# A change to a kernel

A Trainium2 kernel in raw Bass. Each change is traced through the code before it is run; then its result is given, and at the end why.

## The inputs

From the reference program:

~~~python
kernel_name = 'mk_decoder_postln_d2_seqx_r8_881eb0'
~~~

The reference program's inputs, by name, type and shape:

~~~text
x: float32 [4, 512, 128]
ctx_1024: float32 [4, 77, 128]
L0_attn_w_q: float32 [16, 128, 64]
L0_attn_w_k: float32 [16, 128, 64]
L0_attn_w_v: float32 [16, 128, 64]
L0_attn_w_o: float32 [1024, 128]
L0_xattn_wq: float32 [128, 128]
L0_xattn_bq: float32 [128]
L0_xattn_wk: float32 [128, 128]
L0_xattn_bk: float32 [128]
L0_xattn_wv: float32 [128, 128]
L0_xattn_bv: float32 [128]
L0_xattn_wo: float32 [128, 128]
L0_xattn_bo: float32 [128]
L0_ffn_auxfree_bias: float32 [8]
L0_ffn_router_w: float32 [8, 128]
L0_ffn_w1: float32 [8, 128, 128]
L0_ffn_w2: float32 [8, 128, 128]
L1_attn_W_q: float32 [128, 128]
L1_attn_b_q: float32 [128]
L1_attn_W_k: float32 [128, 128]
L1_attn_b_k: float32 [128]
L1_attn_W_v: float32 [128, 128]
L1_attn_b_v: float32 [128]
L1_attn_W_o: float32 [128, 128]
L1_attn_b_o: float32 [128]
L1_xattn_Wq: float32 [128, 1024]
L1_xattn_Wkv: float32 [128, 2048]
L1_xattn_Wo: float32 [1024, 128]
L1_xattn_ln1_w: float32 [128]
L1_xattn_ln1_b: float32 [128]
L1_xattn_ln2_w: float32 [128]
L1_xattn_ln2_b: float32 [128]
L1_ffn_up: float32 [8, 256, 128]
L1_ffn_gate: float32 [8, 256, 128]
L1_ffn_down: float32 [8, 128, 256]
L1_ffn_router: float32 [8, 128]
L1_ffn_w_up_s: float32 [256, 128]
L1_ffn_w_gate_s: float32 [256, 128]
L1_ffn_w_down_s: float32 [128, 256]
~~~

## The kernel

This version passes the check below. Parts that the changes do not touch are left out, as marked.

~~~python
import math
from contextlib import ExitStack
import concourse.bass as bass
from concourse import mybir
F32 = mybir.dt.float32
F32R = mybir.dt.float32r
U32 = mybir.dt.uint32
ALU = mybir.AluOpType
ACT = mybir.ActivationFunctionType
AX = mybir.AxisListType.X
P = 128
BATCH = 4
T = 512
TT = T // P
CTX = 77
HEADS = 16
DH = 64
INNER = HEADS * DH
NC = INNER // P
DB = P // HEADS
EXP = 8
HID = 256
KEYS = T + CTX
KPAD = 592
CTX_K = KPAD - T
PAIRS = HEADS // 2
SLOTS = 5
TILES = HEADS * TT
CPAD = CTX + 1
EPS = 1e-5
TH = T // HEADS
PER_BATCH = {
# ... lines 33 to 39 left out
    "v_mm_E": 10, "v_act_E": 5, "v_dve_E": 5, "ctx_mm_E": 1, "ctx_hi_E": 1, "ctx_lo_E": 1,
    "qk_mm_E": 2 * PAIRS, "qk_hi_E": 2 * PAIRS, "qk_lo_E": 2 * PAIRS, "max_E": TT * PAIRS, "negmax_E": TT * PAIRS,
    "cmax_E": PAIRS, "cneg_E": PAIRS, "negall_E": PAIRS, "mt_E": PAIRS, "mrow_E": PAIRS,
    "score_E": SLOTS * PAIRS, "prob_E": SLOTS * PAIRS, "padd_E": (SLOTS - 1) * PAIRS, "pv_E": SLOTS * PAIRS,
# ... lines 44 to 51 stand in the diff
    "dsum_D": HEADS, "rec_D": 4, "w_D": 3, "v_D": 1, "r_D": 3, "r_last_D": 1, "spread_D": 2, "ov_D": 2, "proj_D": 1,
    "resid_E": 1, "xt_F": 1, "x32_F": 1, "gate_F": 2 * EXP + 2, "gated_F": 2 * EXP + 2, "var_F": 2, "rstd_F": 2, "xn_F": TT,
    "route_F": 1, "up_F": 2 * EXP + 2, "silu_F": 2 * EXP + 2, "h_F": 2 * EXP + 2, "down_F": EXP + 1, "acc_F": EXP + 1,
}
def build(nc, a):
    with ExitStack() as ctx:
# ... lines 58 to 65 left out
        def sigs(tag, names):
            return {n: sig(f"{n}_{tag}") for n in names.split()}
        ps = ctx.enter_context(nc.psum_tensor("ps", [P, 8, 512], F32))
        pair = [ps[:, 2 * i:2 * i + 2, :].rearrange("p b c -> p (b c)") for i in range(3)]
        OB, YB = ps[:, 6, :], ps[:, 7, :]
# ... lines 71 to 75 left out
        plain_w = {n: sb(n, s) for n, s in
                   (("wkB", [P, P]), ("wvB", [P, P]), ("woB", [P, P]),
# ... lines 78 to 80 left out
        bqB, bkB, bD, lnE = sb("bqB", [P, 1]), sb("bkB", [P, 1]), sb("bD", [P, 3]), sb("lnE", [P, 4])
        rows_w = {n: sb(n, [P, w]) for n, w in (("bvB", P), ("boB", P), ("boD", P), ("biasC", EXP))}
        x_in, c_in, cz, cT = sb("x_in", [P, TT, P]), sb("c_in", [P, P]), sb("cz", [P, P]), sb("cT", [P, CTX])
        x0, x1, res, x6 = (sb(n, [P, TT, P]) for n in ("x0", "x1", "res", "x6"))
        keyh, keyl, key32 = sb("keyh", [P, KPAD], F32R), sb("keyl", [P, KPAD], F32R), sb("key32", [P, KPAD])
# ... lines 86 to 89 left out
        negm, sums, rec, diag = (sb(n, [P, TILES]) for n in ("negm", "sums", "rec", "diag"))
# ... lines 91 to 117 left out
        pt = rest[NC - 1:NC - 1 + SLOTS]
# ... lines 119 to 122 left out
        qb_h, qb_l = parts(arena_r, T, T)
        kb_h, kb_l = parts(att_w, HEADS * CPAD, HEADS * CPAD)
        kb = [v.rearrange("p (h j) -> p h j", h=HEADS) for v in (kb_h, kb_l)]
        k32, khB, klB = parts(x0[:].rearrange("p t d -> p (t d)"), CTX, CTX, CTX)
        q32, aoT, xb, *pb = parts(arena, *[T] * 3, *[8 * CTX] * 4, *[8 * P] * 2)
        pb, pbtf = pb[0:4], pb[4:6]
        pb = [v.rearrange("p (h j) -> p h j", h=8) for v in pb]
# ... lines 130 to 134 left out
        ex0, ex1, dg0, dg1, qd, kd, vT, ovT, rr, xd, *rest = parts(arena, 4 * 640, 4 * 640, *[4 * P] * 2, *[T] * 4, 4 * T, *[T] * 5, 2 * T, 2 * T, T, T)
# ... lines 136 to 139 left out
        q_scratch = [nc.dram_tensor(f"q_scratch{n}", [2, DB, quarters, HEADS, P], F32, kind="Internal").ap()
                     for n, quarters in enumerate((1, 3))]
        k_scratch = [nc.dram_tensor(f"k_scratch{n}", [2, DB, quarters, 4, HEADS, TH], F32, kind="Internal").ap()
                     for n, quarters in enumerate((1, 3))]
        w_scratch = nc.dram_tensor("w_scratch", [2, P, 6 * INNER], F32, kind="Internal").ap()
        def weights_spread(u):
# ... lines 146 to 148 left out
            return out, w[:, :, :, None].to_broadcast(shape), tok_eye[:][:, None, None, :].to_broadcast(shape)
# ... lines 150 to 156 left out
        x32_ok = sig("xT_copied")
        xt_mm, xh_ok, xl_ok = sig("xT_product"), sig("xT_hi"), sig("xT_lo")
        key_ok = sig("keys_scaled")
        att_in, next_in = sig("attention_weights_in"), sig("next_weights_in")
        idx_ok = sig("router_logits_copied")
        next_x, x_split, x_split_hi = sig("next_x_loaded"), sig("next_x_split"), sig("next_x_hi")
        PAIR = "qk_mm qk_hi qk_lo max negmax mt mrow score prob padd pv z sum recip norm proj"
        att = {"A": sigs("A", PAIR), "E": sigs("E", PAIR + " v_mm v_act v_dve ctx_mm ctx_hi ctx_lo cmax cneg negall resid")}
# ... lines 165 to 171 stand in the diff
        expert_signals = [*F_.values(), idx_ok]
        split_loads = [(raw[i], a[n]) for i, n in enumerate(split_to)]
        small = ("wkB", "wvB")
        first_loads = [(head_mask[:], a["head_mask"]), (bkB[:], a["bkB"]), (bqB[:], a["bqB"]), (bD[:], a["bD"]), (lnE[:], a["lnE"]),
                       (ident[:], a["ident"]), (tok_eye[:], a["tok_eye"]), (expert_no[:], a["expert_no"])]
        first_loads += [(t[:], a[n].partition_broadcast(P)) for n, t in rows_w.items()]
        first_loads += [(plain_w[n][:], a[n]) for n in small]
        plain_loads = [(t[:], a[n]) for n, t in plain_w.items() if n not in small] + [(spread[:], a["spread"]), (att_wo[:], a["woA"])]
        def batch_inputs(one):
            return [(x_in[:], a["x"][one]), (c_in[0:CTX], a["ctx"][one]), (cT[:], a["cT"][one])]
# ... lines 182 to 186 left out
        def past(signal):
            shift = 1 if signal in head_signals else -1 if signal in expert_signals else 0
            return (batch[0] + shift) * PER_BATCH[signal.name]
# ... lines 190 to 222 left out
        def _(dve):
            nc.vector.memset(key32[:, KEYS:KPAD], 0.0).then_inc(const_ok, 1)
# ... lines 225 to 229 left out
            for i, ((h, l), r) in enumerate(zip(split_to.values(), raw)):
                dve.wait_ge(w_hi, i + 1)
                nc.vector.scalar_tensor_tensor(out=l, in0=r, scalar=DH ** -0.5 if i in (0, 3) else 1.0, in1=h.bitcast(F32),
                                               op0=ALU.mult, op1=ALU.subtract).then_inc(w_lo, 1)
# ... lines 234 to 240 left out
        def _(pe):
# ... lines 242 to 247 left out
            def project(w, p, bank):
                product(ps[:, bank, :], [x[:, P * p:P * p + P] for x in w], (xh, xl)).then_inc(h["qk_mm"], 1)
# ... lines 250 to 277 left out
        def _(act):
            h = next_head
            for n, (dst, bank) in enumerate(((kh[0], 2), (qh[0], 3), (kh[1], 4), (qh[1], 5))):
                act.wait_ge(h["qk_mm"], n + 1)
                nc.scalar.copy(dst, ps[:, bank, :]).then_inc(h["qk_hi"], 1)
            for g in range(2 * TT):
                k, half = divmod(g, 2)
                act.wait_ge(h["v_mm"], g + 1)
                nc.scalar.copy(V[:, k, 512 * half:512 * half + 512], ps[:, g % 2, :]).then_inc(h["v_act"], 1)
            act.wait_ge(h["mt"], 1)
            nc.scalar.copy(mrow, ps[:, 3, :]).then_inc(h["mrow"], 1)
        @block.vector
        def _(dve):
# ... lines 291 to 294 left out
            nc.vector.tensor_tensor(xl, xT_in, xh.bitcast(F32), ALU.subtract).then_inc(x_split, 1)
            for n, (dst, hi, bank) in enumerate(((kl[0], kh[0], 2), (ql[0], qh[0], 3), (kl[1], kh[1], 4), (ql[1], qh[1], 5))):
                dve.wait_ge(h["qk_hi"], n + 1)
                nc.vector.tensor_tensor(dst, ps[:, bank, :], hi.bitcast(F32), ALU.subtract).then_inc(h["qk_lo"], 1)
# ... lines 299 to 307 left out
        def _(sp):
            for b in range(BATCH):
                batch[0] = b
                sp.wait_ge(att["A"]["proj"], past(att["A"]["proj"]) + 1)
                sp.wait_ge(B_["score"], past(B_["score"]) + 2 * TT)
# ... lines 313 to 322 left out
                for i in range(2):
                    sp.dma_start(q_scratch[1][i].rearrange("x u c t -> c x u t"), qk_hl[i][:, P:T]).then_inc(D_["scratch1"], 16)
                sp.wait_ge(D_["zero"], past(D_["zero"]) + 1)
                sp.wait_ge(D_["scratch0"], past(D_["scratch0"]) + 16 * 4)
                for u in range(4):
# ... lines 328 to 332 left out
                    if u >= 2:
                        sp.wait_ge(D_["score"], past(D_["score"]) + 16 * (u - 1))
                    part, at = min(u, 1), max(u - 1, 0)
                    src = q_scratch[part][:, :, at].rearrange("n x c t -> (n x) (c t)")[:, None].to_broadcast([2 * DB, 2, QW])
                    sp.dma_start(qk_parts[u % 2][0:4 * DB].bitcast(F32), src).then_inc(D_[f"qk{u}"], 16)
                    for n in range(2):
                        src = k_scratch[part][:, :, at].rearrange("n x e c t -> x n (e c t)")
                        sp.dma_start(qk_parts[2 + u % 2][2 * DB * n:2 * DB * n + 2 * DB].bitcast(F32), src).then_inc(D_[f"qk{u}"], 16)
# ... lines 341 to 348 left out
                if b + 1 < BATCH:
                    sp.wait_ge(att["E"]["qk_mm"], past(att["E"]["qk_mm"]) + 2 * PAIRS)
                    sp.dma_start(att_w[:].bitcast(F32), w_scratch[0]).then_inc(next_in, 16)
                    sp.wait_ge(att["E"]["proj"], past(att["E"]["proj"]) + 1)
# ... lines 353 to 357 left out
        def _(pool):
# ... lines 359 to 368 left out
            def add_probs(s, nk, p):
                rows = [P] * TT + [CTX]
                for k in range(1, nk):
                    n = (nk - 1) * p + k - 1
                    first = pt[nk * p % SLOTS] if k == 1 else acc[p % 2]
                    pool.wait_ge(s["prob"], past(s["prob"]) + nk * p + k + 1)
# ... lines 375 to 379 left out
                    nc.gpsimd.tensor_tensor(acc[p % 2][0:r], first[0:r], pt[(nk * p + k) % SLOTS][0:r], ALU.add).then_inc(s["padd"], 1)
            for b in range(BATCH):
                batch[0] = b
                for p in range(PAIRS):
# ... lines 384 to 388 left out
                    if p == 3:
                        inverse_roots(b, 0)
                        if b:
                            pool.wait_ge(att["E"]["resid"], past(att["E"]["resid"]))
                        nc.gpsimd.memset(v_m, 0.0).then_inc(B_["vzero"], 1)
                    if p == 4:
                        pool.wait_ge(B_["vzero"], past(B_["vzero"]) + 1)
                        pool.wait_ge(B_["v"], past(B_["v"]) + 1)
                        for l in range(4):
                            ins = nc.gpsimd.tensor_copy(v_m[0:CTX, 4 * l:4 * l + 4, DB * l:DB * l + DB],
                                                        v_b[:, TH * l:TH * l + TH].rearrange("p (g d) -> p g d", g=4))
                        ins.then_inc(B_["vm"], 1)
                pool.wait_ge(att["A"]["qk_mm"], past(att["A"]["qk_mm"]) + 2 * (PAIRS - 2))
                pool.wait_ge(kept_A, 16)
                pool.wait_ge(B_["ksplit"], past(B_["ksplit"]) + 1)
                for x, src in zip(kb, (khB, klB)):
                    nc.gpsimd.memset(x[:, :, CTX:CPAD].bitcast(F32), 0.0)
                    ins = nc.gpsimd.tensor_tensor(x[:, :, 0:CTX], src[:, None, :].to_broadcast([P, HEADS, CTX]),
                                                  head_mask[:][:, :, None].to_broadcast([P, HEADS, CTX]), ALU.mult)
                ins.then_inc(B_["kb"], 1)
                inverse_roots(b, 1)
# ... lines 410 to 416 stand in the diff
                inverse_roots(b, 2)
                pool.wait_ge(C_["gin"], past(C_["gin"]) + 1)
                nc.gpsimd.tensor_tensor(gl[:], euler[:], gl[:], ALU.pow).then_inc(C_["gexp"], 1)
                pool.wait_ge(xn_ok, past(xn_ok) + normed(2))
# ... lines 421 to 423 left out
                nc.gpsimd.tensor_tensor(xd.rearrange("p (t d) -> p t d", t=TT), x0[:],
                                        rows_w["boD"][:][:, None, :].to_broadcast([P, TT, P]), ALU.add).then_inc(D_["resid"], 1)
                for e in range(HEADS):
                    pool.wait_ge(D_["prob"], past(D_["prob"]) + 4 * e + 4)
# ... lines 428 to 430 left out
                    nc.gpsimd.tensor_tensor(dg[e % 2], v, ident[:, None, :].to_broadcast([P, 4, P]), ALU.mult).then_inc(D_["mask"], 1)
                    pool.wait_ge(D_["mask"], past(D_["mask"]) + e + 1)
                    half = dg[e % 2][:, :, 0:P // 2]
                    nc.gpsimd.tensor_tensor(half, half, dg[e % 2][:, :, P // 2:P], ALU.add).then_inc(D_["fold"], 1)
                    if e % 4 == 1 and e > 1:
                        u = (e - 5) // 4
                        c = slice(16 * u, 16 * u + 16)
                        pool.wait_ge(D_["rec"], past(D_["rec"]) + u + 1)
                        nc.gpsimd.tensor_tensor(diag[:, c], diag[:, c], rec[:, c], ALU.mult).then_inc(D_["w"], 1)
                        pool.wait_ge(D_["w"], past(D_["w"]) + u + 1)
                        nc.gpsimd.tensor_tensor(*weights_spread(u), ALU.mult).then_inc(D_["r"], 1)
# ... lines 442 to 451 left out
        def _(pe):
            XT = (xh, xl)
            tok = [slice(P * t, P * t + P) for t in range(TT)]
# ... lines 455 to 457 left out
            def mm(out, lhsT, rhs, start=True, stop=True):
                return pe.matmul(out, lhsT, rhs, start=start, stop=stop, skip_group_check=True)
# ... lines 460 to 466 left out
            def stay_warm(n, bank=0):
                for _ in range(n):
                    mm(ps[:, bank, :], split_w["wqB"][0][:], split_w["w1C"][0][:, 0:512])
            def transpose_x(b, k, src, idle, bank=0):
                stay_warm(idle, bank)
                for t in range(TT):
                    pe.wait_ge(xn_ok, past(xn_ok) + normed(k - 1) + t + 1)
                    ins = pe.transpose(YB[:, tok[t]], src[:, t], ident[:])
                ins.then_inc(xt_mm, 1)
# ... lines 476 to 527 left out
            def attention(b, stage, nk, beside=None):
# ... lines 529 to 531 left out
                def project_k(p):
# ... lines 533 to 535 left out
                    elif p <= 2:
                        pe.wait_ge(B_["v"], past(B_["v"]) + 1)
# ... lines 538 to 558 left out
                def score(p, k):
# ... lines 560 to 563 left out
                    if nk * p + k >= 1:
                        pe.wait_ge(s["prob"], past(s["prob"]) + nk * p + k)
# ... lines 566 to 572 left out
                    ins.then_inc(s["score"], 1)
                def weigh(p, k):
                    pe.wait_ge(s["prob"], past(s["prob"]) + nk * p + k + 1)
# ... lines 576 to 581 left out
                    ins.then_inc(s["pv"], 1)
# ... lines 583 to 593 left out
                def project_chunk(c):
# ... lines 595 to 603 left out
                    pe.wait_ge(s["norm"], past(s["norm"]) + c + 1)
# ... lines 605 to 626 left out
                for p in range(PAIRS):
# ... lines 628 to 661 left out
                    if nk > TT:
                        weigh(p, 2)
                        score(p, 4)
# ... lines 665 to 675 left out
                last = PAIRS - 1
                for c in range(NC - 2):
                    project_chunk(c)
                for k in range(2 if nk == TT else 3, nk):
                    weigh(last, k)
                total(last)
# ... lines 682 to 684 left out
                project_chunk(NC - 1).then_inc(s["proj"], 1)
            def next_values():
                h = next_head
                pe.wait_ge(h["negmax"], past(h["negmax"]) + TT)
# ... lines 689 to 699 stand in the diff
                if b:
                    pe.wait_ge(att["E"]["resid"], past(att["E"]["resid"]))
                mm(ps[:, 4, 0:CTX], plain_w["wkB"][:], cT[:])
                mm(ps[0:CTX, 5, 0:P], cT[:], plain_w["wvB"][:]).then_inc(B_["kv"], 1)
            def small_heads(b):
# ... lines 705 to 711 stand in the diff
                for n in range(2 * TT + 4):
                    if n < 2 * TT:
                        i, half = divmod(n, 2)
                        if n >= 2:
                            pe.wait_ge(s["sub"], past(s["sub"]) + n - 1)
                        for g in (2 * half, 2 * half + 1):
                            at = slice(4 * CPAD * g, 4 * CPAD * (g + 1))
                            ins = mm3(ps[:, g, 0:4 * CPAD], (qb_h[:, tok[i]], qb_l[:, tok[i]]), (kb_h[:, at], kb_l[:, at]))
                        ins.then_inc(s["score"], 1)
                    m = n - 3
# ... lines 722 to 728 stand in the diff
                            for h in range(4):
# ... lines 730 to 735 stand in the diff
                        for l in (2 * half, 2 * half + 1):
                            for g in range(4):
# ... lines 738 to 744 stand in the diff
                ins.then_inc(s["route"], 1)
# ... lines 746 to 751 stand in the diff
                    if e < EXP:
                        if e >= 2:
                            pe.wait_ge(s["act"], past(s["act"]) + e - 1)
                        mm3(ps[:, e % 2, :], cols(split_w["w1C"], slice(P * e, P * e + P)), XT).then_inc(s["up"], 1)
                    if e >= 1:
# ... lines 757 to 760 left out
                        for t in range(TT):
                            ins = mm(ps[:, 2 + d % 3, tok[t]], ht[d % 2][:, 0, tok[t]], plain_w["w2C"][:, d, :])
# ... lines 763 to 765 left out
            def experts_xt():
                if batch[0] < BATCH:
                    pe.wait_ge(xn_ok, past(xn_ok))
                for t in range(TT):
                    if batch[0] == BATCH:
                        pe.wait_ge(xn_ok, past(xn_ok) - TT + t + 1)
                    ins = pe.transpose(OB[:, tok[t]], x6[:, t], ident[:])
                ins.then_inc(F_["xt"], 1)
            def gate(j, bank):
                e, c = divmod(j, 2)
                mm(ps[:, bank, :], plain_w["gateF"][:, e, P * c:P * c + P], key32[:, 0:T]).then_inc(F_["gate"], 1)
            def up(j, bank):
                e, c = divmod(j, 2)
                mm(ps[:, bank, :], plain_w["upF"][:, e, P * c:P * c + P], key32[:, 0:T]).then_inc(F_["up"], 1)
# ... lines 780 to 794 left out
            def diagonal_attention(b, experts):
# ... lines 796 to 813 left out
                for n in range(TILES):
# ... lines 815 to 818 left out
                    if n >= 5:
                        pe.wait_ge(s["prob"], past(s["prob"]) + n - 4)
                    mm(ps[:, n % 5, :], ks[u % 2][:, e % 4, 4 * i:4 * i + 4, :].rearrange("p c t -> p (c t)"),
                       qs[u % 2][:, :, TH * (e % 4):TH * (e % 4) + TH]).then_inc(s["score"], 1)
# ... lines 823 to 832 left out
                pe.wait_ge(s["prob"], past(s["prob"]) + TILES - 4)
                pe.wait_ge(s["r"], past(s["r"]) + 3)
                for u in range(TT):
                    if u == TT - 1:
                        pe.wait_ge(s["r_last"], past(s["r_last"]) + 1)
                    for i in range(4):
                        ins = mm(ps[:, 4 if u < TT - 1 else 0, tok[u]], spread[:, i, :], rr[:, i, tok[u]], start=i == 0, stop=i == 3)
                    if u >= TT - 2:
                        ins.then_inc(s["spread"], 1)
                for t in range(TT):
                    pe.wait_ge(s["ov"], past(s["ov"]) + (1 if t < TT - 1 else 2))
                    ins = mm(ps[:, 1, tok[t]], ovT[:, tok[t]], plain_w["woD"][:])
                ins.then_inc(s["proj"], 1)
# ... lines 846 to 859 left out
                        d = (j - 3) // 2
                        if d >= 2:
                            pe.wait_ge(s["acc"], past(s["acc"]) + d - 1)
                        down(d, 4 + d % 2)
# ... lines 864 to 870 stand in the diff
                diagonal_attention(b, b > 0)
                stay_warm(14, 5)
                pe.wait_ge(xn_ok, past(xn_ok) + normed(0))
                pe.transpose(OB[:, 0:CTX], cz[0:CTX, :], ident[0:CTX, 0:CTX]).then_inc(xt_mm, 1)
                transpose_x(b, 4, x0, 0, 5)
# ... lines 876 to 878 left out
            stay_warm(22)
# ... lines 880 to 882 left out
        def _(act):
            rows = [P] * TT + [CTX]
            def x_hi(b, j, src=None):
                if src is None:
                    act.wait_ge(xt_mm, past(xt_mm) + j)
                    nc.scalar.copy(xh, YB).then_inc(xh_ok, 1)
                else:
                    nc.scalar.copy(keyh[:, 0:src.shape[1]], src).then_inc(xh_ok, 1)
            def head_hi(h, dst, bank, n):
                act.wait_ge(h["qk_mm"], past(h["qk_mm"]) + n)
                nc.scalar.copy(dst, ps[:, bank, :]).then_inc(h["qk_hi"], 1)
            def one_value(h, g, banks):
                k, half = divmod(g, 2)
                act.wait_ge(h["v_mm"], past(h["v_mm"]) + g + 1)
                nc.scalar.copy(V[0:rows[k], k, 512 * half:512 * half + 512], ps[0:rows[k], banks[g % 4], :]).then_inc(h["v_act"], 1)
            def head_rows(h, bank):
                act.wait_ge(h["mt"], past(h["mt"]) + 1)
                nc.scalar.copy(mrow, ps[:, bank, :]).then_inc(h["mrow"], 1)
            def begin_attention(s):
                act.wait_ge(s["ctx_mm"], past(s["ctx_mm"]) + 1)
                nc.scalar.copy(ctx_kh.rearrange("p (b c) -> p b c", b=2), ps[:, 6:8, 0:PAIRS // 2 * CTX_K]).then_inc(s["ctx_hi"], 1)
# ... lines 904 to 910 left out
            def attention(b, stage, nk):
# ... lines 912 to 914 left out
                def k_hi(p):
                    act.wait_ge(s["qk_mm"], past(s["qk_mm"]) + 2 * p + 1 - qk0)
                    nc.scalar.copy(kh[p % 3], ps[:, 5, :]).then_inc(s["qk_hi"], 1)
                def q_hi(p):
                    act.wait_ge(s["qk_mm"], past(s["qk_mm"]) + 2 * p + 2 - qk0)
                    nc.scalar.copy(qh[p % 3], ps[:, 4, :]).then_inc(s["qk_hi"], 1)
                def max_rows(p):
                    act.wait_ge(s["mt"], past(s["mt"]) + p + 1 - row0)
                    nc.scalar.copy(mrow, ps[:, 3, :]).then_inc(s["mrow"], 1)
                def prob(p, k):
                    i, n = nk * p + k, rows[k]
                    act.wait_ge(s["score"], past(s["score"]) + i + 1)
                    if b == 0 and nk == TT and i == 1:
                        act.wait_ge(kept_E, 16)
                    if i >= SLOTS:
                        old, ok = divmod(i - SLOTS, nk)
                        act.wait_ge(s["pv"], past(s["pv"]) + i - SLOTS + 1)
                        act.wait_ge(s["padd"], past(s["padd"]) + (nk - 1) * old + max(ok, 1))
                    nc.scalar.activation(pt[i % SLOTS][0:n].rearrange("p (hh t) -> p hh t", hh=2), ps[0:n, 0:2, :], ACT.Exp
                                         ).then_inc(s["prob"], 1)
                def keep_z(p):
                    act.wait_ge(s["pv"], past(s["pv"]) + nk * (p + 1))
                    nc.scalar.copy(ZT[p], ps[:, 2, :]).then_inc(s["z"], 1)
                for p in range(PAIRS):
                    more = p + 2 < PAIRS
                    prob(p, 0)
                    if p >= 1:
                        keep_z(p - 1)
                    for k in range(1, nk):
                        prob(p, k)
                    if more:
                        k_hi(p + 2)
                        q_hi(p + 2)
# ... lines 948 to 965 left out
            def experts_x():
                act.wait_ge(F_["xt"], past(F_["xt"]) + 1)
                nc.scalar.copy(key32[:, 0:T], OB).then_inc(F_["x32"], 1)
            for b in range(BATCH):
                batch[0] = b
# ... lines 971 to 991 stand in the diff
                    if e >= 2:
                        act.wait_ge(s["down"], past(s["down"]) + e - 1)
                    nc.scalar.activation(ht[e % 2][:, 0, :], ps[:, e % 2, :], ACT.Gelu).then_inc(s["act"], 1)
                    if b and e == 5:
# ... lines 996 to 1000 left out
                x_hi(b, 3)
                s = D_
                for i, src in enumerate((qd, kd)):
                    act.wait_ge(s["qk32"], past(s["qk32"]) + i + 1)
                    nc.scalar.copy(qk_hl[2 * i].bitcast(F32R), src).then_inc(s["hi"], 1)
# ... lines 1006 to 1008 left out
                for n in range(TILES):
# ... lines 1010 to 1013 left out
                    nc.scalar.activation(ex[e % 2][:, T * i:T * i + T], ps[:, n % 5, :], ACT.Exp,
                                         bias=negm[:, n:n + 1], accum_out=sums[:, n:n + 1]).then_inc(s["prob"], 1)
# ... lines 1016 to 1018 left out
                x_hi(b, 4, key32[:])
# ... lines 1020 to 1030 left out
        def _(dve):
# ... lines 1032 to 1036 left out
            def link(ins):
                steps[0] += 1
                ins.then_inc(vstep, 1)
                dve.wait_ge(vstep, steps[0])
# ... lines 1041 to 1044 left out
            def norm_stats(src, mean_var, eps_var, ready, rows, halves):
# ... lines 1046 to 1052 left out
                for i, h in enumerate(halves):
# ... lines 1054 to 1057 left out
                    if ready is not None:
                        v.tensor_scalar(eps_var[0:rows, h], mean_var[0:rows, h, 1], EPS, None, ALU.add).then_inc(ready, 1)
            HALVES = [slice(0, 2), slice(2, 4)]
            def apply_norm(k, src, dst, rows=P, n=TT, root=rstd):
                for i, h in enumerate(HALVES if n == TT else [slice(0, n)]):
# ... lines 1063 to 1065 left out
                    for t in range(h.start, h.stop):
                        v.tensor_scalar(dst[0:rows, t, :], src[0:rows, t, :], mv[0:rows, t, 0:1], root[0:rows, t:t + 1],
                                        ALU.subtract, ALU.mult).then_inc(xn_ok, 1)
            def norm(b, k, src, dst, rows=P, n=TT, beside=None):
# ... lines 1070 to 1073 left out
            def norm_of_norm(src, once, twice):
                norm_stats(src, mv, veps, None, P, HALVES)
                for h in HALVES:
                    v.tensor_scalar(veps5[:, h], mv[:, h, 1], 1.0 + EPS, EPS * EPS, ALU.mult, ALU.add).then_inc(var_ok, 1)
                for h in HALVES:
                    v.tensor_scalar(veps[:, h], mv[:, h, 1], EPS, None, ALU.add).then_inc(var_ok, 1)
# ... lines 1080 to 1083 left out
            def experts_norm():
                for i, h in enumerate(HALVES):
                    dve.wait_ge(F_["rstd"], past(F_["rstd"]) + i + 1)
                    for t in range(h.start, h.stop):
                        v.tensor_scalar(x6[:, t, :], x6[:, t, :], mv6[:, t, 0:1], rstd6[:, t:t + 1],
                                        ALU.subtract, ALU.mult).then_inc(F_["xn"], 1)
            def x_copy(b, k):
                dve.wait_ge(xt_mm, past(xt_mm) + k)
                v.tensor_copy(key32[:, 0:T], YB).then_inc(x32_ok, 1)
            def x_lo(b, j, src=None, width=T):
                dve.wait_ge(xh_ok, past(xh_ok) + j)
                v.tensor_tensor(keyl[:, 0:width], YB if src is None else src, keyh[:, 0:width].bitcast(F32),
                                         ALU.subtract).then_inc(xl_ok, 1)
            def head_lo(h, dst, hi, bank, n):
                dve.wait_ge(h["qk_hi"], past(h["qk_hi"]) + n)
                v.tensor_tensor(dst, ps[:, bank, :], hi.bitcast(F32), ALU.subtract).then_inc(h["qk_lo"], 1)
# ... lines 1100 to 1106 left out
            def split_next_x():
                v.tensor_copy(xh, xT_in).then_inc(x_split_hi, 1)
                dve.wait_ge(x_split_hi, past(x_split_hi) + 1)
                v.tensor_tensor(xl, xT_in, xh.bitcast(F32), ALU.subtract).then_inc(x_split, 1)
            def begin_attention(s):
                dve.wait_ge(s["ctx_hi"], past(s["ctx_hi"]) + 1)
                v.tensor_tensor(ctx_kl.rearrange("p (b c) -> p b c", b=2), ps[:, 6:8, 0:PAIRS // 2 * CTX_K],
                                ctx_kh.rearrange("p (b c) -> p b c", b=2).bitcast(F32), ALU.subtract).then_inc(s["ctx_lo"], 1)
# ... lines 1115 to 1133 left out
            def attention(b, stage, nk):
# ... lines 1135 to 1137 left out
                def k_lo(p):
                    dve.wait_ge(s["qk_hi"], past(s["qk_hi"]) + 2 * p + 1 - qk0)
                    v.tensor_tensor(kl[p % 3], ps[:, 5, :], kh[p % 3].bitcast(F32), ALU.subtract).then_inc(s["qk_lo"], 1)
                def q_lo(p):
                    dve.wait_ge(s["qk_hi"], past(s["qk_hi"]) + 2 * p + 2 - qk0)
                    v.tensor_tensor(ql[p % 3], ps[:, 4, :], qh[p % 3].bitcast(F32), ALU.subtract).then_inc(s["qk_lo"], 1)
# ... lines 1144 to 1146 left out
                def reciprocal(p, half):
                    if half == 0:
                        dve.wait_ge(s["sum"], past(s["sum"]) + p + 1)
                        if p >= 1:
                            dve.wait_ge(s["norm"], past(s["norm"]) + p)
                    c = slice(T // 2 * half, T // 2 * half + T // 2)
                    v.reciprocal(over_sum[:, c], ps[:, 3, c]).then_inc(s["recip"], 1)
                def normalise(p):
                    dve.wait_ge(s["recip"], past(s["recip"]) + 2 * p + 2)
                    dve.wait_ge(s["z"], past(s["z"]) + p + 1)
                    v.tensor_tensor(ZT[p], ZT[p], over_sum[:], ALU.mult).then_inc(s["norm"], 1)
                for p in range(PAIRS):
# ... lines 1159 to 1167 left out
                    if nk == TT and p == 1 and b:
                        dve.wait_ge(att["E"]["resid"], past(att["E"]["resid"]))
# ... lines 1170 to 1214 left out
                last = PAIRS - 1
                reciprocal(last, 0)
                reciprocal(last, 1)
                normalise(last)
                dve.wait_ge(s["proj"], past(s["proj"]) + 1)
# ... lines 1220 to 1235 stand in the diff
                        S = ps[:, 2 * half:2 * half + 2, 0:4 * CPAD].rearrange("p b (h j) -> p b h j", h=4)[:, :, :, 0:CTX]
                        m = negm[:, 8 * n:8 * n + 8].rearrange("p (b h) -> p b h", b=2)
                        dve.wait_ge(s["score"], past(s["score"]) + n + 1)
                        link(v.tensor_reduce(m, S, AX, ALU.max))
                        if n >= 4:
                            dve.wait_ge(s["tr"], past(s["tr"]) + 2 * (n - 4) + 2)
                        v.tensor_tensor(pb[n % 4].rearrange("p (b h) j -> p b h j", b=2), S,
                                        over(m, [P, 2, 4, CTX], 3), ALU.subtract).then_inc(s["sub"], 1)
                    if n >= 1:
                        c = slice(8 * n - 8, 8 * n)
# ... lines 1246 to 1251 stand in the diff
                    ins = v.max(top[:, t, :], scores[:, t, :])
                link(ins)
                for t in range(TT):
                    ins = v.max_index(idx[:, t, :], top[:, t, :], scores[:, t, :])
                link(ins)
                link(v.tensor_copy(idxf[:], idx[:]))
            def one_hot(dst, n):
                return v.tensor_tensor(dst[:], over(expert_no[:], [P, TT, EXP], 1),
                                       idxf[:, :, n:n + 1].to_broadcast([P, TT, EXP]), ALU.is_equal)
            def accumulate(s, e, x, out, bank, weighted=True):
# ... lines 1262 to 1264 left out
                for t in range(TT):
                    base = (x if e == 0 else out)[:, t, :]
                    o = ps[:, bank, P * t:P * t + P]
                    if weighted:
                        ins = v.scalar_tensor_tensor(out=out[:, t, :], in0=o, scalar=comb[:, t, e:e + 1], in1=base,
                                                     op0=ALU.mult, op1=ALU.add)
                    else:
                        ins = v.tensor_tensor(out[:, t, :], o, base, ALU.add)
                ins.then_inc(s["acc"], 1)
            def gelu_experts(b):
                s = C_
                dve.wait_ge(s["route"], past(s["route"]) + 1)
                logits = YB[:, 0:TT * EXP].rearrange("p (t e) -> p t e", t=TT)
                v.tensor_copy(lg[:], logits)
                link(v.tensor_tensor(biased[:], logits, over(rows_w["biasC"][:], [P, TT, EXP], 1), ALU.add))
                pick(b, biased)
                one_hot(oh1, 0)
                link(one_hot(oh2, 1))
# ... lines 1283 to 1286 left out
                v.tensor_tensor(gl[:], gl[:], over(gm[:], [P, TT, 2], 2), ALU.subtract).then_inc(s["gin"], 1)
# ... lines 1288 to 1297 left out
            def gated(j):
                f = F_
                dve.wait_ge(f["silu"], past(f["silu"]) + j + 1)
                v.scalar_tensor_tensor(out=silu[j % 2], in0=silu[j % 2], scalar=1.0, in1=ps[:, 5, :],
                                       op0=ALU.add, op1=ALU.mult).then_inc(f["gated"], 1)
            def hidden(j):
# ... lines 1304 to 1309 left out
                v.scalar_tensor_tensor(out=ht[e % 2][:, c, :], in0=silu[j % 2], scalar=0.5, in1=ps[:, 6, :],
                                       op0=ALU.mult, op1=ALU.mult).then_inc(f["h"], 1)
            def add_expert(d):
                accumulate(F_, d, x6, x6, 7, weighted=d < EXP)
            def copy_logits():
                dve.wait_ge(F_["route"], past(F_["route"]) + 1)
                v.tensor_copy(lg[:], YB[:, 0:TT * EXP].rearrange("p (t e) -> p t e", t=TT)).then_inc(idx_ok, 1)
# ... lines 1317 to 1320 left out
            def diagonal_sum(d):
                s = D_
                dve.wait_ge(s["fold"], past(s["fold"]) + d + 1)
                v.tensor_reduce(diag[:, 4 * d:4 * d + 4], dg[d % 2][:, :, 0:P // 2], AX, ALU.add).then_inc(s["dsum"], 1)
                if d % 4 == 3:
                    c = slice(4 * d - 12, 4 * d + 4)
                    v.reciprocal(rec[:, c], sums[:, c]).then_inc(s["rec"], 1)
            def diagonal_attention(b, experts):
# ... lines 1329 to 1335 left out
                for i, dst in enumerate((qd, kd)):
                    dve.wait_ge(s["qkv"], past(s["qkv"]) + i + 1)
                    v.tensor_scalar(dst, ps[:, i, :], bD[:, i:i + 1], P ** -0.5, ALU.add, ALU.mult).then_inc(s["qk32"], 1)
                for i, src in enumerate((qd, kd)):
                    dve.wait_ge(s["hi"], past(s["hi"]) + i + 1)
                    v.tensor_tensor(qk_hl[2 * i + 1].bitcast(F32R), src, qk_hl[2 * i], ALU.subtract).then_inc(s["lo"], 1)
                dve.wait_ge(s["qkv"], past(s["qkv"]) + 3)
                v.tensor_scalar(vT, ps[:, 2, :], bD[:, 2:3], None, ALU.add).then_inc(s["v"], 1)
# ... lines 1344 to 1352 left out
                for n in range(TILES):
                    e, i = divmod(n, 4)
                    dve.wait_ge(s["score"], past(s["score"]) + n + 1)
# ... lines 1356 to 1376 left out
                dve.wait_ge(s["rec"], past(s["rec"]) + 4)
                link(v.tensor_tensor(diag[:, c], diag[:, c], rec[:, c], ALU.mult))
                v.tensor_tensor(*weights_spread(TT - 1), ALU.mult).then_inc(s["r_last"], 1)
                for u, (bank, at) in enumerate(((4, slice(0, T - P)), (0, slice(T - P, T)))):
                    dve.wait_ge(s["spread"], past(s["spread"]) + u + 1)
                    v.tensor_tensor(ovT[:, at], ps[:, bank, at], vT[:, at], ALU.mult).then_inc(s["ov"], 1)
                dve.wait_ge(s["proj"], past(s["proj"]) + 1)
            def swiglu_experts():
                s = F_
                for j in range(2 * EXP + 2):
# ... lines 1387 to 1393 left out
                    v.tensor_tensor(ht[e % 2][:, c, :], ps[:, 2 * (j % 2) + 1, :], silu[j % 2], ALU.mult).then_inc(s["h"], 1)
# ... lines 1395 to 1397 left out
            for b in range(BATCH):
# ... lines 1399 to 1401 left out
                dve.wait_ge(B_["kb"], past(B_["kb"]) + 1)
# ... lines 1403 to 1405 left out
                dve.wait_ge(B_["resid"], past(B_["resid"]) + 1)
# ... lines 1407 to 1412 left out
                dve.wait_ge(D_["resid"], past(D_["resid"]) + 1)
# ... lines 1414 to 1418 left out
                v.tensor_scalar(key32[:, 0:T], YB, lnE[:, 2:3], lnE[:, 3:4], ALU.mult, ALU.add).then_inc(key_ok, 1)
# ... lines 1420 to 1426 left out
                ins.then_inc(att["E"]["resid"], 1)
            dve.wait_ge(att["E"]["resid"], past(att["E"]["resid"]) + 1)
# ... lines 1429 to 1482 left out
~~~

## The check

Each version is built for the chip and then run in the instruction-level simulator with its race detector on. The run must end, and the outputs must be finite and agree with the reference within bounds. A version can fail by a data race, a semaphore race, a deadlock, NaN or inf, wrong values, a read of memory that it has not written, or a refusal by the build. The simulator fills memory that was never written with NaN and refuses most reads of bytes that still belong to an earlier tile.

## Change 1, to the kernel above

~~~diff
--- before.py
+++ after.py
@@ -44,8 +44,8 @@
     "z_E": PAIRS, "sum_E": PAIRS, "recip_E": 2 * PAIRS, "norm_E": PAIRS, "proj_E": 1,
     "v_mm_next_A": 2 * TT, "v_act_next_A": 2 * TT, "qk_mm_next_A": 4, "qk_hi_next_A": 4, "qk_lo_next_A": 4,
     "max_next_A": TT, "negmax_next_A": TT, "mt_next_A": 1, "mrow_next_A": 1,
-    "kv_B": 1, "ksplit_B": 1, "kb_B": 1, "v_B": 1, "vzero_B": 1, "vm_B": 1, "q_mm_B": 1, "q_B": 1, "score_B": 2 * TT, "sub_B": 2 * TT,
-    "prob_B": 2 * TT, "rec_B": 2 * TT, "norm_B": 2 * TT, "tr_B": 4 * TT, "pt_B": 4 * TT, "pv_B": 2 * TT, "aot_B": 1, "resid_B": 1, "proj_B": 1,
+    "kv_B": 1, "ksplit_B": 1, "kb_B": 1, "v_B": 1, "vzero_B": 1, "vm_B": 1, "q_mm_B": 1, "q_hi_B": 1, "q_B": 1, "norm_last_B": 1, "score_B": 2 * TT, "sub_B": 2 * TT,
+    "prob_B": 2 * TT, "rec_B": 2 * TT, "norm_B": 2 * TT - 1, "tr_B": 4 * TT, "pt_B": 4 * TT, "pv_B": 2 * TT, "aot_B": 2, "resid_B": 1, "proj_B": 1,
     "route_C": 1, "gin_C": 1, "gexp_C": 1, "up_C": EXP, "act_C": EXP, "down_C": EXP, "acc_C": EXP,
     "fold_D": HEADS, "resid_D": 1, "zero_D": 1, "qkv_D": 3, "qk32_D": 2, "hi_D": 2, "lo_D": 2, "scratch0_D": 64, "scratch1_D": 64,
     "qk0_D": 48, "qk1_D": 48, "qk2_D": 48, "qk3_D": 48, "score_D": TILES, "negmax_D": TILES, "prob_D": TILES, "mask_D": HEADS,
@@ -165,7 +165,7 @@
         next_head = sigs("next_A", "v_mm v_act qk_mm qk_hi qk_lo max negmax mt mrow")
         head_signals = [*next_head.values(), x_split, x_split_hi]
         BEGUN = {"A": (4, TT, 1), "E": (0, 0, 0)}
-        B_ = sigs("B", "kv ksplit kb v vzero vm q_mm q score sub prob rec norm tr pt pv aot resid proj")
+        B_ = sigs("B", "kv ksplit kb v vzero vm q_mm q_hi q norm_last score sub prob rec norm tr pt pv aot resid proj")
         C_ = sigs("C", "route gin gexp up act down acc")
         D_ = sigs("D", "fold resid zero qkv qk32 hi lo scratch0 scratch1 qk0 qk1 qk2 qk3 score negmax prob mask dsum rec w v r r_last spread ov proj")
         F_ = sigs("F", "xt x32 route gate up silu gated h down acc var rstd xn")
@@ -410,7 +410,7 @@
                 pool.wait_ge(xn_ok, past(xn_ok) + normed(1))
                 nc.gpsimd.tensor_tensor(xb.rearrange("p (t d) -> p t d", t=TT), x0[:], rows_w["boB"][:][:, None, :].to_broadcast([P, TT, P]),
                                         ALU.add).then_inc(B_["resid"], 1)
-                for n in range(2 * TT):
+                for n in range(2 * TT - 1):
                     pool.wait_ge(B_["rec"], past(B_["rec"]) + n + 1)
                     nc.gpsimd.tensor_tensor(pb[n % 4], pb[n % 4], rec[:, 8 * n:8 * n + 8][:, :, None].to_broadcast([P, 8, CTX]),
                                             ALU.mult).then_inc(B_["norm"], 1)
@@ -689,11 +689,6 @@
                 pe.wait_ge(att["E"]["prob"], past(att["E"]["prob"]) + (TT + 1) * PAIRS)
                 for g in range(2 * TT):
                     one_value(h, TT, g, (0, 1, 6, 7), split=False)
-            def project(b, s, ready, srcT, w, out):
-                pe.wait_ge(ready, past(ready) + 1)
-                for t in range(TT):
-                    ins = mm(out[:, tok[t]], srcT[:, tok[t]], w[:])
-                ins.then_inc(s["proj"], 1)
             def small_heads_kv(b):
                 if b:
                     pe.wait_ge(loaded, past(loaded))
@@ -705,7 +700,7 @@
                 s = B_
                 pe.wait_ge(xl_ok, past(xl_ok) + 1)
                 mm3(ps[:, 7, :], cols(split_w["wqB"], slice(0, P)), XT).then_inc(s["q_mm"], 1)
-                stay_warm(8)
+                stay_warm(6)
                 pe.wait_ge(s["kb"], past(s["kb"]) + 1)
                 pe.wait_ge(s["vm"], past(s["vm"]) + 1)
                 pe.wait_ge(s["q"], past(s["q"]) + 1)
@@ -722,7 +717,7 @@
                     if m == 0:
                         stay_warm(8, 6)
                     if 0 <= m < 2 * TT:
-                        pe.wait_ge(s["norm"], past(s["norm"]) + m + 1)
+                        pe.wait_ge(s["norm"] if m < 2 * TT - 1 else s["norm_last"], past(s["norm"] if m < 2 * TT - 1 else s["norm_last"]) + (m + 1 if m < 2 * TT - 1 else 1))
                         for g in range(2):
                             if m >= 1:
                                 pe.wait_ge(s["pt"], past(s["pt"]) + 2 * m + g - 1)
@@ -730,6 +725,10 @@
                                 ins = pe.transpose(ps[0:CTX, 4 + g, P * h:P * h + P], pb[m % 4][:, 4 * g + h, :], ident[:])
                             ins.then_inc(s["tr"], 1)
                     m = n - 4
+                    if m == 2 * TT - 2:
+                        pe.wait_ge(s["aot"], past(s["aot"]) + 1)
+                        for t in range(TT - 1):
+                            mm(YB[:, tok[t]], aoT[:, tok[t]], plain_w["woB"][:])
                     if m >= 0:
                         q, half = divmod(m, 2)
                         pe.wait_ge(s["pt"], past(s["pt"]) + 2 * m + 2)
@@ -738,7 +737,8 @@
                                 ins = mm(OB[TH * g:TH * g + TH, tok[q]], v_m[:, 4 * l + g, :], pbt[m % 2][:, 4 * (l - 2 * half) + g, :],
                                          start=l == 0, stop=l == 3)
                         ins.then_inc(s["pv"], 1)
-                project(b, s, s["aot"], aoT, plain_w["woB"], YB)
+                pe.wait_ge(s["aot"], past(s["aot"]) + 2)
+                mm(YB[:, tok[TT - 1]], aoT[:, tok[TT - 1]], plain_w["woB"][:]).then_inc(s["proj"], 1)
             def route(s, w):
                 for t in range(TT):
                     ins = mm(YB[:, EXP * t:EXP * t + EXP], key32[:, tok[t]], plain_w[w][:])
@@ -746,6 +746,7 @@
             def gelu_experts(b):
                 s = C_
                 pe.wait_ge(x32_ok, past(x32_ok) + 1)
+                pe.wait_ge(xh_ok, past(xh_ok) + 2)
                 route(s, "rC")
                 pe.wait_ge(xl_ok, past(xl_ok) + 2)
                 for e in range(EXP + 1):
@@ -864,7 +865,7 @@
             for b in range(BATCH):
                 batch[0] = b
                 attention(b, "A", TT)
-                transpose_x(b, 1, x0, 22)
+                transpose_x(b, 1, x0, 14)
                 small_heads(b)
                 transpose_x(b, 2, x1, 18)
                 gelu_experts(b)
@@ -971,21 +972,24 @@
                 attention(b, "A", TT)
                 x_hi(b, 1)
                 s = B_
+                act.wait_ge(s["q_mm"], past(s["q_mm"]) + 1)
+                nc.scalar.activation(qb_h, YB, ACT.Identity, bias=bqB[:, 0:1]).then_inc(s["q_hi"], 1)
                 for n in range(2 * TT + 3):
-                    if n < 2 * TT:
-                        act.wait_ge(s["sub"], past(s["sub"]) + n + 1)
-                        nc.scalar.activation(pb[n % 4], pb[n % 4], ACT.Exp).then_inc(s["prob"], 1)
                     m = n - 3
                     if m >= 0:
                         if m >= 2:
                             act.wait_ge(s["pv"], past(s["pv"]) + m - 1)
+                        if m == 2 * TT - 1:
+                            nc.scalar.copy(aoT[:, 0:T - P], OB[:, 0:T - P]).then_inc(s["aot"], 1)
                         for g in range(2):
                             act.wait_ge(s["tr"], past(s["tr"]) + 2 * m + g + 1)
                             nc.scalar.copy(pbtf[m % 2][0:CTX, 4 * P * g:4 * P * g + 4 * P], ps[0:CTX, 4 + g, :]).then_inc(s["pt"], 1)
+                    if n < 2 * TT:
+                        act.wait_ge(s["sub"], past(s["sub"]) + n + 1)
+                        nc.scalar.activation(pb[n % 4], pb[n % 4], ACT.Exp).then_inc(s["prob"], 1)
                 act.wait_ge(s["pv"], past(s["pv"]) + 2 * TT)
-                nc.scalar.copy(aoT, OB).then_inc(s["aot"], 1)
-                act.wait_ge(x32_ok, past(x32_ok) + 1)
-                x_hi(b, 2, key32[:, 0:T])
+                nc.scalar.copy(aoT[:, T - P:T], OB[:, T - P:T]).then_inc(s["aot"], 1)
+                x_hi(b, 2)
                 s = C_
                 for e in range(EXP):
                     act.wait_ge(s["up"], past(s["up"]) + e + 1)
@@ -1220,16 +1224,16 @@
             def small_heads_kv(b):
                 s = B_
                 dve.wait_ge(s["kv"], past(s["kv"]) + 1)
-                link(v.tensor_scalar(k32, ps[:, 4, 0:CTX], bkB[:, 0:1], None, ALU.add))
+                link(v.tensor_scalar(k32, ps[:, 4, 0:CTX], bkB[:, 0:1], DB ** -0.5, ALU.add, ALU.mult))
                 link(v.tensor_copy(khB.bitcast(F32R), k32))
                 v.tensor_tensor(klB.bitcast(F32R), k32, khB, ALU.subtract).then_inc(s["ksplit"], 1)
                 v.tensor_tensor(v_b[:], ps[0:CTX, 5, 0:P], rows_w["bvB"][0:CTX], ALU.add).then_inc(s["v"], 1)
             def small_heads(b):
                 s = B_
                 dve.wait_ge(s["q_mm"], past(s["q_mm"]) + 1)
-                link(v.tensor_scalar(q32, YB, bqB[:, 0:1], DB ** -0.5, ALU.add, ALU.mult))
-                link(v.tensor_copy(qb_h, q32))
-                v.tensor_tensor(qb_l, q32, qb_h.bitcast(F32), ALU.subtract).then_inc(s["q"], 1)
+                dve.wait_ge(s["q_hi"], past(s["q_hi"]) + 1)
+                v.scalar_tensor_tensor(out=qb_l, in0=YB, scalar=bqB[:, 0:1], in1=qb_h.bitcast(F32), op0=ALU.add, op1=ALU.subtract
+                                       ).then_inc(s["q"], 1)
                 for n in range(2 * TT + 1):
                     if n < 2 * TT:
                         half = n % 2
@@ -1246,6 +1250,10 @@
                         dve.wait_ge(s["prob"], past(s["prob"]) + n)
                         link(v.tensor_reduce(sums[:, c], pb[(n - 1) % 4], AX, ALU.add))
                         v.reciprocal(rec[:, c], sums[:, c]).then_inc(s["rec"], 1)
+                last = 2 * TT - 1
+                dve.wait_ge(s["rec"], past(s["rec"]) + last + 1)
+                v.tensor_tensor(pb[last % 4], pb[last % 4], rec[:, 8 * last:8 * last + 8][:, :, None].to_broadcast([P, 8, CTX]),
+                                ALU.mult).then_inc(s["norm_last"], 1)
                 dve.wait_ge(s["proj"], past(s["proj"]) + 1)
             def pick(b, scores):
                 for t in range(TT):
~~~

### Trace

1. The diff, in order.
   - `PER_BATCH`: adds `q_hi_B` and `norm_last_B`, `norm_B` becomes 7, `aot_B` becomes 2.
   - `B_`: two new names.
   - Pool: normalises n = 0..6 only.
   - PE: `project` removed, `stay_warm(6)`.
   - PE: the transposes of m = 7 wait on `norm_last`.
   - PE: three YB (bank 7) products at m = 6, the fourth after the loop.
   - PE: `gelu_experts` also waits `xh_ok` + 2, and `transpose_x(b, 1, x0, 14)`.
   - ACT: writes `qb_h` from YB, moves Exp behind the `pbtf` copies, and copies OB (bank 6) in two parts.
   - ACT: `x_hi(b, 2)` reads YB instead of `key32`.
   - DVE: the scale moves to `k32`, `qb_l` comes straight from YB, and DVE normalises n = 7.

2. Counts. `norm`: Pool gives 7, and PE waits for m + 1 up to 7. `norm_last`: one increment. `q_hi`: one. `aot`: two, both from ACT. `xh_ok` rises to 2 in a batch at `x_hi(b, 2)`. Each new signal's name with its tag is a `PER_BATCH` key, so `past` resolves. `vstep` is a running counter, so dropping links leaves it consistent.

3. Who orders `qb_h`? ACT waits `q_mm`, which PE issues after `xl_ok` + 1. DVE raises that after the norm of x0, itself behind its wait on `kb`. Pool's earlier additions precede `kb`. Earlier PE matmuls complete in order. The old DVE writer had the same trigger. `bqB` shares `first_loads` with `bkB`, which DVE has used by then; the load wait itself is left out. ACT reads YB first, then DVE waits `q_hi` and reads YB. PE waits `q` before touching bank 7 again. These accesses are ordered.

4. Values: before, (q+bq)·s times (k+bk). Now (q+bq) times (k+bk)·s, s = `DB ** -0.5`. Low part: (YB + bq) − high, with one PSUM tensor input and one SBUF tensor input, which is legal. Identity adds the pointer bias before the function. The pad columns remain zero. `q32` loses both writer and readers. No value changes beyond rounding.

5. Does the reordered ACT loop deadlock? Trip n copies m = n−3, then does Exp n.
   - n = 0..2: Exp only, so `prob` = 3.
   - n = 3: needs `tr` 1 and 2. PE's trip 3 transposes m = 0 after `norm` 1, which needs `rec` 1 and so `prob` 1, already given. PE's score 3 needs `sub` 2, given by DVE. Then Exp 3 needs `sub` 4, which needs score 4.
   - DVE trip 4: sub 4 needs `tr` 2, given at PE trip 3, then `prob` 4 from Exp 3. Both are reached.
   - n = 7: m = 4 needs `pv` 3 (PE trip 6) and `tr` 10 (PE trip 7). The latter needs `norm` 5, so `prob` 5 from Exp 4, and `pt` 8 from ACT trip 6. Then Exp 7 needs `sub` 8, whose `tr` 8 came at PE trip 6.
   The loop advances.

6. The tail. DVE trip 8 waits `prob` 8, gives `rec` 8, waits for it and writes `pb[3]`. Pool's last access to `pb[3]` was for n = 3, before `tr` 8, which sub 7 waited on. PE trip 10 waits `norm_last`, then `pt` 13 and 14 from ACT trip 9, and gives `tr` 15 and 16. It then waits `aot` 1. ACT trip 10 needs only `pv` 6, from PE trip 9, to give `aot` 1, before asking for `tr` 15. No cycle forms.

7. Do ACT and PE meet on OB? ACT's first copy begins with m = 0..5 finished. PE's next OB write (m = 6) sits behind `aot` 1. Columns 0..383 belong to q = 0..2, complete after m = 5. The last copy follows `pv` 8. `stay_warm(8, 6)` ran at trip 3, before any weighing. Bank 6 is ordered.

8. YB products: tokens 0..2 read `aoT[:, 0:384]` after `aot` 1; token 3 reads the rest after `aot` 2. Each is a single start matmul. The later one clears bits, not data, and nothing accumulates. DVE reads bank 7 only after `proj`. `aoT`, `xb` and the `pb` slots are separate parts of `arena`, so an earlier write of `aoT` hits none of them.

9. `x_hi(b, 2)`: both it and `x_copy` (`v.tensor_copy(key32[:, 0:T], YB)`) are released by `xt_mm` + 2. ACT's former `x32_ok` wait is gone. So could ACT and DVE read bank 7 together? In the printed lines nothing orders the two reads; DVE's call site is left out. They change no bytes, so there is no read/write race. The Trainium skill, on the PSUM page, says that reads by two engines in one bank and quadrant do collide on silicon. Whether the simulator's detector counts a read against a read is not shown. This remains open.

10. The following write: `route` overwrites YB. It waits `x32_ok` + 1 for DVE's read and now `xh_ok` + 2 for ACT's. `route` does not wait for `xl_ok` + 2, so the low part has to come from `key32`; its call is left out. ACT's `xh` write follows `xt_mm` + 2, after the old `xh` reads in PE's order. Dropping ACT's `x32_ok` wait frees no write to `key32`, since ACT no longer reads it there.

11. Pool moves on after n = 6. Its `inverse_roots(b, 2)` depends on later variances, and `gl` on `gin`; its next overlay writes follow `xn_ok` normed(2), behind DVE's `proj` wait. The early exit exposes no `pb` bytes.

12. Weighing: values, counts, progress and every write/read pair close. The riskiest access is the YB read in `x_hi(b, 2)`. The write after it is closed by `pe.wait_ge(xh_ok, past(xh_ok) + 2)`; its overlap with DVE's read is the one exposure, and would be reported as a bank conflict if reads count. The forecast is a pass, with that reservation.

Verdict before the run: it passes the check (chance of passing: 62 in 100).

### Result

The version failed with a data race.

~~~text
PsumBankConflict: PSUM bank conflict (core 0): Activation READ(ps) and the earlier DVE READ(ps) both use PSUM bank 7, partitions 0-31, and nothing orders them: the earlier instruction is DVE instruction #165 and engine Activation is only synchronized with DVE instructions through #164.
Prior Instruction I-14415 : DVE TensorCopy wait:S[xT_product]>=2 out=[dt.float32@key32_set:[[592, 128], [1, 512]]] in=[dt.float32@ps_set+3584:[[4096, 128], [1, 512]]]  update:S[xT_copied]++1
Current Instruction I-11542 : ACT TensorCopy wait:S[xT_product]>=2 out=[dt.float32r@keyh_set:[[592, 128], [1, 512]]] in=[dt.float32@ps_set+3584:[[4096, 128], [1, 512]]]  update:S[xT_hi]++1
~~~

## Trying a fix

Step 9 already found this fault: its two reads of PSUM bank 7, both released by `xT_product` 2, are DVE's copy I-14415 into `key32` (#165) and ACT's copy I-11542 into `keyh`, while ACT is synchronized only through #164. ACT must wait for `xT_copied` before `x_hi(b, 2)`; it may still read `YB`.

~~~diff
--- before.py
+++ after.py
@@ -990,4 +990,5 @@
                 act.wait_ge(s["pv"], past(s["pv"]) + 2 * TT)
                 nc.scalar.copy(aoT[:, T - P:T], OB[:, T - P:T]).then_inc(s["aot"], 1)
+                act.wait_ge(x32_ok, past(x32_ok) + 1)
                 x_hi(b, 2)
                 s = C_
~~~

The wait places ACT's bank 7 read after DVE's copy; `route` still waits for both before writing. The count is the one the former wait used, and DVE's copy needs only `xt_mm`, not ACT's new high part, so no cycle forms. The other new bank 7 read, for `qb_h`, is ordered by `q_hi`. The remaining risk is a later conflict that this stop hid, around `norm_last` or left-out overlay writes, and it weighs modestly. Chance of passing: 87 in 100.

The patched version passed the check.

The run confirms that ordering ACT's `YB` read after DVE's copy removes the reported conflict and that no second fault stops the check; the patched version was not run on a chip. The patch cures the fault and keeps the rest of change 1, ACT's read of `YB` included. It gives up only the freedom of the two bank 7 reads to overlap.

## Why change 1 failed

The deciding rule comes from the Trainium skill's PSUM page: two engines may not access one bank and quadrant at once, and reads against reads count. Before the change, `act.wait_ge(x32_ok, past(x32_ok) + 1)` put ACT after DVE's copy, and the source `key32` kept ACT off the bank. On a chip, the page reports error 1004 and mostly wrong data for such overlapping reads.

The trace in hindsight. Step 9 found the exact pair and then left it: "They change no bytes, so there is no read/write race", and "Whether the simulator's detector counts a read against a read is not shown. This remains open." Step 12 kept the reservation but forecast a pass. Step 9 had itself cited the page that lists read against read as a collision, which is reason enough to ask for a wait. The run shows that the check reports such an unordered pair as a failure.

Step 3 had traced an order for the new `qb_h` read, where `q_hi` separates the two reads of bank 7; the same standard would have failed step 9's pair.

Step 10 correctly puts `route` after both reads, but that concerns a later write, not the two readers. The patched version shows no second fault, so the counts and the progress argued in steps 2, 5 and 6 hold.

To carry over. When a copy's source moves from SBUF to a PSUM bank, list every access to that bank and quadrant by another engine, reads included, and require that semaphore waits, direct or through other instructions, or a barrier such as `nc.all_engine_barrier()` order each of them before or after the new read; a wait in front of the next writer does not order two readers.
